# A change to a kernel

A Trainium2 kernel in Tile. Each change is traced through the code before it is run; then its result is given, and at the end why.

## The kernel

This version passes the check below. Parts that the changes do not touch are left out, as marked.

~~~python
from collections import deque
from contextlib import ExitStack
import concourse.bass as bass
import concourse.tile as tile
from concourse import mybir
from concourse.bass import ts
from concourse.masks import make_identity
from concourse._compat import with_exitstack
FP = mybir.dt.float32
BF = mybir.dt.bfloat16
I32 = mybir.dt.int32
AF = mybir.ActivationFunctionType
ALU = mybir.AluOpType
AX = mybir.AxisListType
PSUM = bass.MemoryType.PSUM
P = 128
QB = 512
SUPPRESS = 20.0
EPS = 1e-5
def spans(total, step):
    return [(a, min(step, total - a)) for a in range(0, total, step)]
# ... lines 22 to 27 stand in the diff
    NQ = S // P
    NC = C // P
    NCT = CT // P
    NB = S // QB
    QT = QB // P
    TCH = spans(T, P)
    NT = len(TCH)
    TBK = spans(T, 512)
    NK = len(TBK)
    TAIL, NTAIL = TBK[-1]
    masked_names = ["L0_xattn_", "L2_xattn_", "L3_xattn_"]
    NP = 17
    const = ctx.enter_context(tc.tile_pool(name="const", bufs=1))
    weights = ctx.enter_context(tc.tile_pool(name="weights", bufs=2))
    heads = ctx.enter_context(tc.tile_pool(name="heads", bufs=2))
    probs = ctx.enter_context(tc.tile_pool(name="probs", bufs=NP))
    work = ctx.enter_context(tc.tile_pool(name="work", bufs=2))
    small = ctx.enter_context(tc.tile_pool(name="small", bufs=2))
    dram = ctx.enter_context(tc.tile_pool(name="dram", bufs=1, space=bass.MemoryType.DRAM))
    ps_s = ctx.enter_context(tc.tile_pool(name="ps_s", bufs=2, space=PSUM))
    ps_b = ctx.enter_context(tc.tile_pool(name="ps_b", bufs=1, space=PSUM))
    ps_o = ctx.enter_context(tc.tile_pool(name="ps_o", bufs=1, space=PSUM))
    ps_m = ctx.enter_context(tc.tile_pool(name="ps_m", bufs=1, space=PSUM))
# ... lines 51 to 57 stand in the diff
            out=x_sb[:, a : a + n, :],
            in_=x[0, a * P : (a + n) * P, :].rearrange("(n p) c -> p n c", p=P),
        )
    xT_dram = [dram.tile([NB, P, NC, QB], FP, name=f"xT{l}") for l in range(4)]
    ctxT_dram = dram.tile([NK, P, NCT, 512], FP, name="ctxT")
    NL = len(masked_names)
    NTOK = 4 * NL
    def token_numbers():
        idx = const.tile([P, NTOK], I32, name="tok_idx")
        for l, name in enumerate(masked_names):
            for s, which in ((0, "A"), (2, "B")):
                nc.sync.dma_start(
                    out=idx[:, 4 * l + s : 4 * l + s + 2],
                    in_=t[name + "token_indices_" + which]
# ... lines 72 to 81 stand in the diff
        pos = probs.tile([P, N], FP, name="p")
        nc.gpsimd.iota(
            pos[:, :NT], pattern=[[P, NT]], base=0, channel_multiplier=1,
# ... lines 85 to 91 left out
        def across(v):
            return v.rearrange("p (j o) -> p j o", o=1).to_broadcast(square)
        def along(v):
            return v.rearrange("p (o i) -> p o i", o=1).to_broadcast(square)
        before = probs.tile(square, FP, name="p")
        nc.gpsimd.memset(before, 1.0)
        nc.gpsimd.affine_select(
            before, before, pattern=[[1, NTOK], [-1, NTOK]], compare_op=ALU.is_gt, fill=0.0,
            base=0, channel_multiplier=0,
        )
# ... lines 102 to 126 stand in the diff
        def at_positions(v):
            return v.rearrange("p (n o) -> p n o", o=1).to_broadcast(wide)
        test = probs.tile(wide, FP, name="p")
# ... lines 130 to 146 stand in the diff
        n = TBK[i][1]
        nc.sync.dma_start(out=ct[:, :, :n], in_=ctxT_dram[i, :, :, :n])
        return ct
    def first_context_slice(i):
        ct = work.tile([P, NCT, 512], FP, name="ct")
        for c in range(4 * i, min(4 * i + 4, NT)):
            a, n = TCH[c]
            rows = probs.tile([P, CT], FP, name="p")
            nc.gpsimd.indirect_dma_start(
                out=rows[:n, :], out_offset=None, in_=cond[0],
                in_offset=bass.IndirectOffsetOnAxis(ap=src_rows[:n, c : c + 1], axis=0),
# ... lines 158 to 169 stand in the diff
    MX, RA, RB, RE = 0, 3, 6, 9
    HALVES = (0, 64)
    max_keys = const.tile([P, P], BF, name="max_keys")
    tail_keys = [const.tile([P, NTAIL], BF, name=f"tail_keys{l}") for l in range(NL)]
    max_cols = const.tile([P, QT, P], FP, name="max_cols")
    bias_rows = const.tile([P, S], BF, name="bias_rows")
    def three_parts(src, shape, put):
# ... lines 177 to 195 stand in the diff
            three_parts(masks[:, m, :], [NQ], lambda i: parts[:, 3 * m + i, :])
# ... lines 197 to 234 stand in the diff
    for name in masked_names:
        bo_of.append(const.tile([P, C], FP, name="bo_" + name))
# ... lines 237 to 251 left out
    class Masked:
        BLOCKS, HEADS = 8, 2
        SUBS = [(0, 1)]
        def __init__(self, l):
            self.l, self.name = l, masked_names[l]
        def load(self, n):
            u = Block()
            u.layer, u.n = self, n
            u.wq = weights.tile([P, NC, P], FP, name="wq")
            u.wk = weights.tile([P, NCT, P], FP, name="wk")
            u.wv = weights.tile([P, NCT, P], FP, name="wv")
            u.wo = weights.tile([P, C], FP, name="wo")
            for to, w in ((u.wq, "Wq"), (u.wk, "Wk"), (u.wv, "Wv")):
                nc.sync.dma_start(
                    out=to,
                    in_=t[self.name + w][:, ts(n, P)].rearrange("(k p) f -> p k f", p=P),
                )
            nc.sync.dma_start(out=u.wo, in_=t[self.name + "Wo"][ts(n, P), :])
            return u
        def wo(self, u, sub):
            return u.wo
        def key_groups(self, u, slices):
            def begin():
                u.kT = heads.tile([P, T], FP, name="kT")
                u.v = heads.tile([P, NT, P], FP, name="v")
            def keys(i, k0, k1):
                a, n = TBK[i]
# ... lines 279 to 290 stand in the diff
                    u.pv = ps_m.tile([P, 4, P], FP, name="pm")
# ... lines 292 to 304 stand in the diff
                found.append(
                    [lambda i=i, c=c: values(i, c) for c in range(4 * i, min(4 * i + 4, NT))]
                )
            return found
        def unit_groups(self, unit):
            xt = unit.load_x()
# ... lines 311 to 328 stand in the diff
            pass
    class Grouped:
        BLOCKS, HEADS = 4, 2
        SUBS = [(0, 1), (2, 3)]
        name = "L1_xattn_"
        OWN = 32
# ... lines 335 to 347 left out
        def load(self, n):
            u = Block()
            u.layer, u.n = self, n
            if n == 0:
                self.sel_q = self.stackers("sel_q", self.Q_PARTS)
                self.sel_k = self.stackers("sel_k", self.K_PARTS)
                self.last_q = const.tile([P, 2, P], BF, name="last_q")
                self.last_k = const.tile([P, 4, P], BF, name="last_k")
                nc.gpsimd.memset(self.last_q, 0.0)
                nc.gpsimd.memset(self.last_k, 0.0)
                for h, r in enumerate(HALVES):
                    to = slice(r + self.OWN, r + self.OWN + 16)
                    for i in range(2):
                        j = 64 + 16 * self.SUBS[i][h]
                        nc.gpsimd.tensor_copy(self.last_q[:, i, to], ident[:, j : j + 16])
                    for g in range(4):
                        j = 64 + 16 * g
                        nc.gpsimd.tensor_copy(self.last_k[:, g, to], ident[:, j : j + 16])
                self.wk = weights.tile([P, NCT, 2, 64], FP, name="wk")
                self.wv = weights.tile([P, NCT, 64], FP, name="wv")
                for half in range(2):
                    nc.sync.dma_start(
                        out=self.wk[:, :, half, :],
                        in_=t[self.name + "wk"].rearrange("(k p) f -> p k f", p=P),
                    )
                nc.sync.dma_start(
                    out=self.wv, in_=t[self.name + "wv"].rearrange("(k p) f -> p k f", p=P)
                )
            u.wq = weights.tile([P, NC, 2, 64], FP, name="wq")
            for half in range(2):
                nc.sync.dma_start(
                    out=u.wq[:, :, half, :],
                    in_=t[self.name + "wq"][:, ts(n, 64)].rearrange("(k p) f -> p k f", p=P),
                )
            u.wo_of = weights.tile([P, 2, C], FP, name="wo")
            nc.gpsimd.memset(u.wo_of, 0.0)
            for i in range(2):
                for h, r in enumerate(HALVES):
                    j = 64 * n + 16 * self.SUBS[i][h]
                    nc.sync.dma_start(
                        out=u.wo_of[r : r + 16, i, :], in_=t[self.name + "wo"][j : j + 16, :]
                    )
            return u
        def wo(self, u, sub):
# ... lines 392 to 416 stand in the diff
                both = kT[:, :].bitcast(BF)
                u.k8, u.k9 = both[:, :T], both[:, T:]
                u.v = heads.tile([P, NT, P], FP, name="v")
                nc.gpsimd.memset(u.v, 0.0)
                for r in HALVES:
                    nc.gpsimd.memset(u.v[:, :, r + 16 : r + 17], 1.0)
                if u.n == 0:
                    self.ka = heads.tile([P, T], BF, name="ka", bufs=1)
                    self.kb = heads.tile([P, T], BF, name="kb", bufs=1)
                    self.vs = heads.tile([P, NT, 64], FP, name="vs", bufs=1)
            def keys(i, k0, k1):
                a, n = TBK[i]
# ... lines 429 to 435 stand in the diff
                if k1 == NCT:
                    self.split(u.pk[:, :n], self.ka[:, a : a + n], self.kb[:, a : a + n], 1.0)
            def stacked(a, n):
                self.stack(
                    u.k8[:, a : a + n], self.sel_k, u.n, self.ka[:, a : a + n],
                    self.kb[:, a : a + n],
# ... lines 442 to 452 stand in the diff
                first, last = 4 * i, min(4 * i + 4, NT) - 1
                if c == first:
                    u.pv = ps_m.tile([P, 4, 64], FP, name="pm")
# ... lines 456 to 468 stand in the diff
                        nc.gpsimd.tensor_copy(
                            u.v[:m, c0 : c0 + n, r : r + 16],
                            self.vs[:m, c0 : c0 + n, ts(u.n, 16)],
                        )
            found = [[begin]]
            if u.n == 0:
                for i in range(NK):
                    found.append([lambda i=i: keys(i, 0, 2), lambda i=i: keys(i, 2, NCT)])
                    found.append(
                        [lambda i=i, c=c: values(i, c) for c in range(4 * i, min(4 * i + 4, NT))]
                    )
            found.append([spread])
            for a, n in TBK:
                found.append([lambda a=a, n=n: stacked(a, n)])
                found.append([lambda a=a, n=n: last(a, n)])
            return found
        def unit_groups(self, unit):
            u = unit.u
            found = []
            if unit.sub == 0:
                xt = unit.load_x()
# ... lines 490 to 496 stand in the diff
                    if k == NC - 1:
                        u.qab = heads.tile([P, 2, QB], BF, name="q")
                        self.split(unit.pq, u.qab[:, 0, :], u.qab[:, 1, :], 16 ** -0.5)
                found.append([lambda k=k: queries(k) for k in range(NC)])
            def stacked(h):
                if h == 0:
                    unit.q8 = work.tile([P, 2, QB], BF, name="q8", bufs=3)
                self.stack(
                    unit.q8[:, h, :], self.sel_q, unit.pair[h], u.qab[:, 0, :], u.qab[:, 1, :]
# ... lines 506 to 538 stand in the diff
    def new_rows_groups(l, b):
        layer, found = layers[l], []
        for q in range(b * QT, (b + 1) * QT):
# ... lines 542 to 544 left out
                    layer.xt = work.tile([P, NC, QB], FP, name="xT")
# ... lines 546 to 550 left out
    class Unit:
        def __init__(self, l, u, b, sub):
            self.l, self.u, self.b, self.sub = l, u, b, sub
            self.layer = u.layer
            self.pair = self.layer.SUBS[sub]
            self.masked = isinstance(self.layer, Masked)
            self.p = [None] * NT
# ... lines 558 to 561 left out
            xt = work.tile([P, NC, QB], FP, name="xT")
# ... lines 563 to 569 left out
        def masked_scores(self, c):
            a, m = TCH[c]
# ... lines 572 to 595 stand in the diff
            s = spare()
            full = QT * (NK - 1)
            if i < full:
                q, k = divmod(i, NK - 1)
                todo = [(q, *TBK[k], 0)]
            else:
# ... lines 602 to 615 stand in the diff
                )
        def maxima(self, h):
            if h == 0:
                self.ntop = small.tile([P, 2, QT], FP, name="ntop")
# ... lines 620 to 662 stand in the diff
                elif c:
                    nc.gpsimd.tensor_tensor(self.sums[:m], self.sums[:m], p[:m], ALU.add)
# ... lines 665 to 680 stand in the diff
            if c == 0:
# ... lines 682 to 694 stand in the diff
        def denominators(self, q0):
            if q0 == 0:
                self.pd = ps_m.tile([P, QT, 2], FP, name="pm")
# ... lines 698 to 727 stand in the diff
        def finish_groups(self):
            halves = range(0, QT, 2)
# ... lines 730 to 732 left out
    blocks = [(l, n) for l, layer in enumerate(layers) for n in range(layer.BLOCKS)]
    tok = token_numbers()
    made = {(0, 0): layers[0].load(0)}
    src_rows, src_tail = key_order(tok)
    def run(groups):
        for group in groups:
            for piece in group:
                piece()
    for b in range(NB):
        run(new_rows_groups(0, b))
    first_keys = None
    slices = []
    found = deque()
    for i in range(NK):
        slices.append(first_context_slice(i))
        if not found:
            found.extend(layers[0].key_groups(made[0, 0], slices))
            run([found.popleft()])
        run([found.popleft(), found.popleft()])
    token_rows()
    units = []
    for i, (l, n) in enumerate(blocks):
        for b in range(NB):
            for sub in range(len(layers[l].SUBS)):
                units.append((i, b, sub))
    of = {}
# ... lines 759 to 763 left out
    class Pieces:
        def __init__(self):
            self.now, self.urgent, self.fill = deque(), deque(), deque()
        def pop(self):
            if not self.now:
                queue = self.urgent or self.fill
                if not queue:
                    return
                self.now.extend(queue.popleft())
            self.now.popleft()()
# ... lines 774 to 776 left out
        def flush(self, queue):
            self.close()
            while queue:
                run([queue.popleft()])
        def left(self):
            return len(self.now) + sum(map(len, self.urgent)) + sum(map(len, self.fill))
    pieces = Pieces()
    def start_block(i):
        if i + 1 == len(blocks):
            return
        l, n = blocks[i + 1]
        layer = layers[l]
        nxt = made[l, n] = layer.load(n)
        slices = {}
        def load(i):
            slices[i] = context_slice(i)
        groups = layer.key_groups(nxt, slices)
        if isinstance(layer, Masked) or n == 0:
            for j in range(NK):
                groups[1 + 2 * j] = [lambda j=j: load(j)] + groups[1 + 2 * j]
            load0 = groups[1].pop(0)
            load1 = groups[3].pop(0)
            load0()
            load1()
        pieces.fill.extend(groups)
    def after(k):
        i, b, _ = units[k]
        l, n = blocks[i]
        if n + 1 < layers[l].BLOCKS or not of[k].last:
            return
        if l + 1 < len(layers):
            pieces.urgent.extend(new_rows_groups(l + 1, b))
# ... lines 809 to 813 left out
    DELAY, LAG = 2, 1
    N = len(units) * NT
    turn = 0
    run(unit_of(0).layer.unit_groups(unit_of(0)))
    for step in range(N + NT + DELAY + LAG):
        ka, ca = divmod(step, NT)
        kb, cb = divmod(step - NT - DELAY, NT)
        kv, cv = divmod(step - NT - DELAY - LAG, NT)
        scoring = unit_of(ka) if ka < len(units) else None
        exping = of[kb] if 0 <= kb < len(units) else None
        valuing = of[kv] if 0 <= kv < len(units) else None
        if scoring and ca == 0:
            i, b, sub = units[ka]
            if b == 0 and sub == 0:
                pieces.flush(pieces.urgent)
                pieces.flush(pieces.fill)
                start_block(i)
            if ka + 1 < len(units):
                ahead = units[ka + 1]
                pieces.flush(pieces.urgent)
        three = not (scoring and scoring.masked) and not (exping and exping.masked)
# ... lines 835 to 846 left out
        top = of[ka - 1] if ka and ca < 2 and ka - 1 < len(units) else None
# ... lines 848 to 855 left out
        if top and ca == 0:
            top.maxima(1)
        if top and ca == 1:
            top.maxima_spread()
        if valuing and cv == NT - 1:
            pieces.urgent.extend(valuing.finish_groups())
            after(kv)
        if scoring and ca == 2 and ka + 1 < len(units):
            ahead = unit_of(ka + 1)
            pieces.urgent.extend(ahead.layer.unit_groups(ahead))
        if not top:
            pieces.pop()
            if pieces.left() > 4 * NT:
                pieces.pop()
# ... lines 870 to 897 left out
~~~

## The check

Each version is built for the chip and then run in the instruction-level simulator with its race detector on. The run must end, and the outputs must be finite and agree with the reference within bounds. A version can fail by a data race, a semaphore race, a deadlock, NaN or inf, wrong values, a read of memory that it has not written, or a refusal by the build. The simulator fills memory that was never written with NaN and refuses most reads of bytes that still belong to an earlier tile. Tile gives a tile its slot at its first write; tiles of one tag take their slots in the order in which the code first writes them, while other ready work may be reordered; a deadlock over slots is found when the kernel is built. The race detector takes semaphore waits and drains, with what follows from them, as order. Queue order serves between TensorE's matmuls and transposes, except in the row-tile case below; on another engine it does not order a compute instruction's write after an earlier compute instruction's read, whatever the distance. It also counts as data races, when nothing orders them, two engines on one PSUM bank and 32-partition quadrant, reads included; two matmuls from different row tiles of one tiling mode into one bank and quadrant; and two Pool instructions in which different Q7 cores both read or both write the same 16 partitions, the cores being counted from each operand's start partition. A wait on an engine's compute instruction covers its earlier compute instructions. Most reads of SBUF or PSUM bytes last written under another tensor's name are refused, padding included.

## Change 1, to the kernel above

~~~diff
--- before.py
+++ after.py
@@ -22,6 +22,12 @@
 @with_exitstack
 def tile_cross_attention_stack(ctx: ExitStack, tc: tile.TileContext, t: dict, out: bass.AP):
     nc = tc.nc
+    class InOrder:
+        def __init__(self, engine):
+            self.engine = engine
+        def __getattr__(self, name):
+            return lambda *a, **k: tc.keep_in_program_order(getattr(self.engine, name)(*a, **k))
+    tensor, vector, scalar = InOrder(nc.tensor), InOrder(nc.vector), InOrder(nc.scalar)
     x, cond = t["x"], t["ctx_2048"]
     _, S, C = x.shape
     _, T, CT = cond.shape
@@ -51,7 +57,7 @@
     ident = const.tile([P, P], FP, name="ident")
     make_identity(nc, ident)
     ones = const.tile([P, 1], FP, name="ones")
-    nc.vector.memset(ones, 1.0)
+    vector.memset(ones, 1.0)
     x_sb = const.tile([P, NQ, C], FP, name="x_sb")
     for a, n in spans(NQ, 4):
         nc.scalar.dma_start(
@@ -72,10 +78,10 @@
                     .rearrange("(o s) -> o s", o=1).to_broadcast((P, 2)),
                 )
         tok = const.tile([P, NTOK], FP, name="tok")
-        nc.vector.tensor_copy(tok, idx)
+        vector.tensor_copy(tok, idx)
         wrap = small.tile([P, NTOK], FP, name="wrap", bufs=1)
-        nc.vector.tensor_scalar(wrap, tok, 0.0, float(T), ALU.is_lt, ALU.mult)
-        nc.vector.tensor_tensor(tok, tok, wrap, ALU.add)
+        vector.tensor_scalar(wrap, tok, 0.0, float(T), ALU.is_lt, ALU.mult)
+        vector.tensor_tensor(tok, tok, wrap, ALU.add)
         return tok
     def key_order(tok):
         N = NT + NTAIL
@@ -102,25 +108,25 @@
         pair = probs.tile(square, FP, name="p")
         first = const.tile([P, NTOK], FP, name="first")
         keep = small.tile([P, NTOK], FP, name="keep", bufs=1)
-        nc.vector.tensor_tensor(pair, across(tok), along(tok), ALU.is_equal)
-        nc.vector.tensor_tensor(pair, pair, before, ALU.mult)
-        nc.vector.tensor_reduce(first, pair, AX.X, ALU.max)
-        nc.vector.tensor_scalar(first, first, 0.0, None, ALU.is_equal)
-        nc.vector.scalar_tensor_tensor(first, tok, 0.0, first, ALU.is_ge, ALU.mult)
-        nc.vector.scalar_tensor_tensor(first, tok, float(T), first, ALU.is_lt, ALU.mult)
+        vector.tensor_tensor(pair, across(tok), along(tok), ALU.is_equal)
+        vector.tensor_tensor(pair, pair, before, ALU.mult)
+        vector.tensor_reduce(first, pair, AX.X, ALU.max)
+        vector.tensor_scalar(first, first, 0.0, None, ALU.is_equal)
+        vector.scalar_tensor_tensor(first, tok, 0.0, first, ALU.is_ge, ALU.mult)
+        vector.scalar_tensor_tensor(first, tok, float(T), first, ALU.is_lt, ALU.mult)
         rank = const.tile([P, NTOK], FP, name="rank")
-        nc.vector.tensor_tensor(pair, along(tok), across(tok), ALU.is_lt)
-        nc.vector.tensor_tensor(pair, pair, along(first), ALU.mult)
-        nc.vector.tensor_reduce(rank, pair, AX.X, ALU.add)
+        vector.tensor_tensor(pair, along(tok), across(tok), ALU.is_lt)
+        vector.tensor_tensor(pair, pair, along(first), ALU.mult)
+        vector.tensor_reduce(rank, pair, AX.X, ALU.add)
         count = small.tile([P, 1], FP, name="count", bufs=1)
-        nc.vector.tensor_reduce(count, first, AX.X, ALU.add)
+        vector.tensor_reduce(count, first, AX.X, ALU.add)
         where = small.tile([P, NTOK], FP, name="where", bufs=1)
-        nc.vector.tensor_tensor(where, tok, rank, ALU.subtract)
-        nc.vector.tensor_tensor(where, where, first, ALU.mult)
-        nc.vector.tensor_scalar(keep, first, -4.0 * T, 4.0 * T, ALU.mult, ALU.add)
-        nc.vector.tensor_tensor(where, where, keep, ALU.add)
+        vector.tensor_tensor(where, tok, rank, ALU.subtract)
+        vector.tensor_tensor(where, where, first, ALU.mult)
+        vector.tensor_scalar(keep, first, -4.0 * T, 4.0 * T, ALU.mult, ALU.add)
+        vector.tensor_tensor(where, where, keep, ALU.add)
         mine = small.tile([P, NTOK], FP, name="mine", bufs=1)
-        nc.vector.tensor_tensor(mine, tok, first, ALU.mult)
+        vector.tensor_tensor(mine, tok, first, ALU.mult)
         wide = [P, N, NTOK]
         def tokens_of(v):
             return v.rearrange("p (o j) -> p o j", o=1).to_broadcast(wide)
@@ -130,17 +136,17 @@
         src = const.tile([P, N], FP, name="src")
         spec = probs.tile([P, N], FP, name="p")
         place = probs.tile([P, N], FP, name="p")
-        nc.vector.tensor_tensor(test, at_positions(pos), tokens_of(where), ALU.is_ge)
-        nc.vector.tensor_reduce(src, test, AX.X, ALU.add)
-        nc.vector.tensor_tensor(src, src, pos, ALU.add)
-        nc.vector.tensor_scalar(place, pos, count, float(T), ALU.add, ALU.subtract)
-        nc.vector.scalar_tensor_tensor(src, place, 0.0, src, ALU.is_lt, ALU.mult)
-        nc.vector.tensor_tensor(test, at_positions(place), tokens_of(rank), ALU.is_equal)
-        nc.vector.tensor_tensor(test, test, tokens_of(mine), ALU.mult)
-        nc.vector.tensor_reduce(spec, test, AX.X, ALU.add)
-        nc.vector.tensor_tensor(src, src, spec, ALU.add)
+        vector.tensor_tensor(test, at_positions(pos), tokens_of(where), ALU.is_ge)
+        vector.tensor_reduce(src, test, AX.X, ALU.add)
+        vector.tensor_tensor(src, src, pos, ALU.add)
+        vector.tensor_scalar(place, pos, count, float(T), ALU.add, ALU.subtract)
+        vector.scalar_tensor_tensor(src, place, 0.0, src, ALU.is_lt, ALU.mult)
+        vector.tensor_tensor(test, at_positions(place), tokens_of(rank), ALU.is_equal)
+        vector.tensor_tensor(test, test, tokens_of(mine), ALU.mult)
+        vector.tensor_reduce(spec, test, AX.X, ALU.add)
+        vector.tensor_tensor(src, src, spec, ALU.add)
         rows = const.tile([P, NT], I32, name="src_rows")
-        nc.vector.tensor_copy(rows, src[:, :NT])
+        vector.tensor_copy(rows, src[:, :NT])
         return rows, src[:, NT:]
     def context_slice(i):
         ct = work.tile([P, NCT, 512], FP, name="ct")
@@ -158,12 +164,12 @@
             )
             pt = ps_s.tile([P, NCT, P], FP, name="s")
             for k in range(NCT):
-                nc.tensor.transpose(pt[:, k, :n], rows[:n, ts(k, P)], ident[:n, :n])
+                tensor.transpose(pt[:, k, :n], rows[:n, ts(k, P)], ident[:n, :n])
             to = ct[:, :, a - 512 * i : a - 512 * i + n]
             if c % 2:
-                nc.vector.tensor_copy(to, pt[:, :, :n])
+                vector.tensor_copy(to, pt[:, :, :n])
             else:
-                nc.scalar.copy(to, pt[:, :, :n])
+                scalar.copy(to, pt[:, :, :n])
         n = TBK[i][1]
         nc.sync.dma_start(out=ctxT_dram[i, :, :, :n], in_=ct[:, :, :n])
         return ct
@@ -177,19 +183,19 @@
         rest = src
         for i in range(2):
             part = small.tile([P, *shape], BF, name=f"part{i}")
-            nc.vector.tensor_copy(part, rest)
-            nc.vector.tensor_copy(put(i), part)
+            vector.tensor_copy(part, rest)
+            vector.tensor_copy(put(i), part)
             less = small.tile([P, *shape], FP, name=f"less{i}")
-            nc.vector.tensor_tensor(less, rest, part, ALU.subtract)
+            vector.tensor_tensor(less, rest, part, ALU.subtract)
             rest = less
-        nc.vector.tensor_copy(put(2), rest)
+        vector.tensor_copy(put(2), rest)
     def token_rows():
         masks = probs.tile([P, 2, NQ], FP, name="p")
         with nc.allow_non_contiguous_dma(reason="2048 values of a mask, once"):
             nc.sync.dma_start(out=masks[:, 0, :], in_=t["mask_S_fk1"].rearrange("(n p) -> p n", p=P))
             nc.sync.dma_start(out=masks[:, 1, :], in_=t["mask_S_fk0"].rearrange("(n p) -> p n", p=P))
-        nc.vector.tensor_scalar(masks, masks, -1.0, 1.0, ALU.mult, ALU.add)
-        nc.vector.tensor_scalar(masks, masks, -SUPPRESS, None, ALU.mult)
+        vector.tensor_scalar(masks, masks, -1.0, 1.0, ALU.mult, ALU.add)
+        vector.tensor_scalar(masks, masks, -SUPPRESS, None, ALU.mult)
         nc.gpsimd.memset(max_cols, 0.0)
         parts = probs.tile([P, 6, NQ], FP, name="p")
         for m in range(2):
@@ -197,38 +203,38 @@
         row_of = small.tile([P, 3], FP, name="row_of", bufs=1)
         for j, (r0, r1) in enumerate(((MX, RA), (RA, RB), (RB, RE))):
             for h in HALVES:
-                nc.vector.tensor_reduce(
+                vector.tensor_reduce(
                     row_of[h : h + 64, j : j + 1], ident[h : h + 64, h + r0 : h + r1], AX.X, ALU.add
                 )
         for b in range(NB):
             for h in HALVES:
-                nc.vector.tensor_copy(
+                vector.tensor_copy(
                     max_cols[:, :, h + RA : h + RE],
                     parts[:, :, b * QT : (b + 1) * QT].rearrange("p r q -> p q r"),
                 )
             pt = ps_m.tile([P, QT, P], FP, name="pm")
             for q in range(QT):
-                nc.tensor.transpose(pt[:, q, :], max_cols[:, q, :], ident)
-            nc.vector.tensor_copy(bias_rows[:, ts(b, QB)], pt.rearrange("p a b -> p (a b)"))
+                tensor.transpose(pt[:, q, :], max_cols[:, q, :], ident)
+            vector.tensor_copy(bias_rows[:, ts(b, QB)], pt.rearrange("p a b -> p (a b)"))
         nc.gpsimd.memset(max_cols, 0.0)
-        nc.vector.memset(max_keys, 0.0)
+        vector.memset(max_keys, 0.0)
         for h in HALVES:
-            nc.vector.memset(max_keys[h : h + RA, :], 1.0)
+            vector.memset(max_keys[h : h + RA, :], 1.0)
         for l in range(NL):
             marks = probs.tile([P, 2, NTAIL], FP, name="p")
             for to, j in ((0, 0), (1, 2)):
-                nc.vector.tensor_scalar(
+                vector.tensor_scalar(
                     marks[:, to, :], src_tail, tok[:, 4 * l + j : 4 * l + j + 1], None,
                     ALU.is_equal,
                 )
-                nc.vector.scalar_tensor_tensor(
+                vector.scalar_tensor_tensor(
                     marks[:, to, :], src_tail, tok[:, 4 * l + j + 1 : 4 * l + j + 2],
                     marks[:, to, :], ALU.is_equal, ALU.max,
                 )
             only = probs.tile([P, NTAIL], FP, name="p")
-            nc.vector.tensor_tensor(only, marks[:, 0, :], marks[:, 1, :], ALU.is_gt)
-            nc.vector.tensor_scalar(tail_keys[l], only, row_of[:, 1:2], row_of[:, 0:1], ALU.mult, ALU.add)
-            nc.vector.scalar_tensor_tensor(
+            vector.tensor_tensor(only, marks[:, 0, :], marks[:, 1, :], ALU.is_gt)
+            vector.tensor_scalar(tail_keys[l], only, row_of[:, 1:2], row_of[:, 0:1], ALU.mult, ALU.add)
+            vector.scalar_tensor_tensor(
                 tail_keys[l], marks[:, 1, :], row_of[:, 2:3], tail_keys[l], ALU.mult, ALU.add
             )
     bo_of = []
@@ -279,12 +285,12 @@
                 if k0 == 0:
                     u.pk = ps_m.tile([P, 512], FP, name="pm")
                 for k in range(k0, k1):
-                    nc.tensor.matmul(
+                    tensor.matmul(
                         u.pk[:, :n], u.wk[:, k, :], slices[i][:, k, :n],
                         start=(k == 0), stop=(k == NCT - 1),
                     )
                 if k1 == NCT:
-                    nc.scalar.copy(u.kT[:, a : a + n], u.pk[:, :n])
+                    scalar.copy(u.kT[:, a : a + n], u.pk[:, :n])
             def values(i, c):
                 first, last = 4 * i, min(4 * i + 4, NT) - 1
                 if c == first:
@@ -292,13 +298,13 @@
                 a, m = TCH[c]
                 a -= 512 * i
                 for k in range(NCT):
-                    nc.tensor.matmul(
+                    tensor.matmul(
                         u.pv[:m, c - first, :], slices[i][:, k, a : a + m], u.wv[:, k, :],
                         start=(k == 0), stop=(k == NCT - 1),
                     )
                 if c == last:
                     n = last + 1 - first
-                    nc.scalar.copy(u.v[:m, first : first + n, :], u.pv[:m, :n, :])
+                    scalar.copy(u.v[:m, first : first + n, :], u.pv[:m, :n, :])
             found = [[begin]]
             for i in range(NK):
                 found.append([lambda i=i: keys(i, 0, 2), lambda i=i: keys(i, 2, NCT)])
@@ -311,18 +317,18 @@
             def queries(k):
                 if k == 0:
                     unit.pq = ps_m.tile([P, QB], FP, name="pm")
-                nc.tensor.matmul(
+                tensor.matmul(
                     unit.pq, unit.u.wq[:, k, :], xt[:, k, :], start=(k == 0), stop=(k == NC - 1)
                 )
                 if k == NC - 1:
                     unit.q = heads.tile([P, QB], FP, name="q")
-                    nc.scalar.mul(unit.q, unit.pq, 64 ** -0.5)
+                    scalar.mul(unit.q, unit.pq, 64 ** -0.5)
             return [[lambda k=k: queries(k) for k in range(NC)]]
         def transpose_x(self, xt, q):
             pt = ps_m.tile([P, NC, P], FP, name="pm")
             for k in range(NC):
-                nc.tensor.transpose(pt[:, k, :], x_sb[:, q, ts(k, P)], ident)
-            nc.scalar.copy(xt[:, :, ts(q % QT, P)], pt)
+                tensor.transpose(pt[:, k, :], x_sb[:, q, ts(k, P)], ident)
+            scalar.copy(xt[:, :, ts(q % QT, P)], pt)
             bo = bo_of[self.l]
             nc.gpsimd.tensor_tensor(x_sb[:, q, :], x_sb[:, q, :], bo, ALU.add)
         def before(self, b):
@@ -392,25 +398,25 @@
             return u.wo_of[:, sub, :]
         def split(self, src, a, b, scale):
             top = slice(64, P)
-            nc.scalar.mul(a, src, scale)
+            scalar.mul(a, src, scale)
             rest = work.tile([P, 512], FP, name="rest", bufs=1)
             less = rest[top, : src.shape[1]]
-            nc.vector.scalar_tensor_tensor(
+            vector.scalar_tensor_tensor(
                 less, src[top], scale, a[top], ALU.mult, ALU.subtract
             )
-            nc.vector.tensor_copy(a[top], less)
-            nc.vector.tensor_tensor(b[top], less, a[top], ALU.subtract)
+            vector.tensor_copy(a[top], less)
+            vector.tensor_tensor(b[top], less, a[top], ALU.subtract)
         def stack(self, dst, sel, j, a, b):
             n = a.shape[1]
             ps = ps_m.tile([P, 512], FP, name="pm")
-            nc.tensor.matmul(
+            tensor.matmul(
                 ps[:, :n], sel[0][:, j].rearrange("p t d -> p (t d)"), a, start=True, stop=False
             )
-            nc.tensor.matmul(
+            tensor.matmul(
                 ps[:, :n], sel[1][64:, j].rearrange("p t d -> p (t d)"), b[64:],
                 start=False, stop=True,
             )
-            nc.vector.tensor_copy(dst, ps[:, :n])
+            vector.tensor_copy(dst, ps[:, :n])
         def key_groups(self, u, slices):
             def begin():
                 kT = heads.tile([P, T], FP, name="kT")
@@ -429,7 +435,7 @@
                 if k0 == 0:
                     u.pk = ps_m.tile([P, 512], FP, name="pm")
                 for k in range(k0, k1):
-                    nc.tensor.matmul(
+                    tensor.matmul(
                         u.pk[:, :n], self.wk[:, k].rearrange("p h d -> p (h d)"),
                         slices[i][:, k, :n], start=(k == 0), stop=(k == NCT - 1),
                     )
@@ -442,11 +448,11 @@
                 )
             def last(a, n):
                 ps = ps_m.tile([P, 512], FP, name="pm")
-                nc.tensor.matmul(
+                tensor.matmul(
                     ps[:, :n], self.last_k[64:, u.n, :], self.kb[64:, a : a + n],
                     start=True, stop=True,
                 )
-                nc.scalar.activation(
+                scalar.activation(
                     u.k9[:, a : a + n], ps[:, :n], AF.Identity, bias=one_row
                 )
             def values(i, c):
@@ -456,13 +462,13 @@
                 a, m = TCH[c]
                 a -= 512 * i
                 for k in range(NCT):
-                    nc.tensor.matmul(
+                    tensor.matmul(
                         u.pv[:m, c - first, :], slices[i][:, k, a : a + m], self.wv[:, k, :],
                         start=(k == 0), stop=(k == NCT - 1),
                     )
                 if c == last:
                     n = last + 1 - first
-                    nc.scalar.copy(self.vs[:m, first : first + n, :], u.pv[:m, :n, :])
+                    scalar.copy(self.vs[:m, first : first + n, :], u.pv[:m, :n, :])
             def spread():
                 for r in HALVES:
                     for c0, n, m in ((0, NT - 1, P), (NT - 1, 1, TCH[-1][1])):
@@ -490,7 +496,7 @@
                 def queries(k):
                     if k == 0:
                         unit.pq = ps_m.tile([P, QB], FP, name="pm")
-                    nc.tensor.matmul(
+                    tensor.matmul(
                         unit.pq, u.wq[:, k].rearrange("p h d -> p (h d)"), xt[:, k, :],
                         start=(k == 0), stop=(k == NC - 1),
                     )
@@ -506,33 +512,33 @@
                 )
             def last():
                 ps = ps_m.tile([P, QB], FP, name="pm")
-                nc.tensor.matmul(
+                tensor.matmul(
                     ps, self.last_q[64:, unit.sub, :], u.qab[64:, 1, :], start=True, stop=True
                 )
                 unit.max_rows = work.tile([P, QB], BF, name="max_rows", bufs=3)
-                nc.scalar.copy(unit.max_rows, ps)
+                scalar.copy(unit.max_rows, ps)
             return found + [[lambda: stacked(0)], [lambda: stacked(1)], [last]]
         def before(self, b):
             squares = small.tile([P, QT], FP, name="squares")
             for q in range(QT):
                 sq = work.tile([P, C], FP, name="xrow")
-                nc.scalar.activation(
+                scalar.activation(
                     sq, x_sb[:, b * QT + q, :], AF.Square, accum_out=squares[:, q : q + 1]
                 )
             rms = small.tile([P, QT], FP, name="rms")
-            nc.vector.tensor_scalar(rms, squares, 1.0 / C, EPS, ALU.mult, ALU.add)
-            nc.scalar.activation(rms, rms, AF.Sqrt)
+            vector.tensor_scalar(rms, squares, 1.0 / C, EPS, ALU.mult, ALU.add)
+            scalar.activation(rms, rms, AF.Sqrt)
             self.inv = small.tile([P, QT], FP, name="inv")
-            nc.vector.reciprocal(self.inv, rms)
+            vector.reciprocal(self.inv, rms)
         def transpose_x(self, xt, q):
             xn = work.tile([P, C], FP, name="xrow")
             r = q % QT
-            nc.vector.tensor_scalar(xn, x_sb[:, q, :], self.inv[:, r : r + 1], None, ALU.mult)
+            vector.tensor_scalar(xn, x_sb[:, q, :], self.inv[:, r : r + 1], None, ALU.mult)
             pt = ps_m.tile([P, NC, P], FP, name="pm")
             for k in range(NC):
-                nc.tensor.transpose(pt[:, k, :], xn[:, ts(k, P)], ident)
+                tensor.transpose(pt[:, k, :], xn[:, ts(k, P)], ident)
             for k in range(NC):
-                nc.vector.tensor_scalar(
+                vector.tensor_scalar(
                     xt[:, k, ts(q % QT, P)], pt[:, k, :], normw[:, k : k + 1], None, ALU.mult
                 )
     layers = [Masked(0), Grouped(), Masked(1), Masked(2)]
@@ -572,24 +578,24 @@
             s = ps_s.tile([P, 2, QB], FP, name="s")
             for h in range(2):
                 r = self.rows(h)
-                nc.tensor.matmul(
+                tensor.matmul(
                     s[:m, h, :], self.u.kT[r, a : a + m], self.q[r, :],
                     start=True, stop=(a != TAIL),
                 )
             if a == TAIL:
                 for h in range(2):
                     r = self.rows(h)
-                    nc.tensor.matmul(
+                    tensor.matmul(
                         s[:m, h, :], tail_keys[self.layer.l][r, :], bias_rows[r, ts(self.b, QB)],
                         start=False, stop=True,
                     )
             p = self.p[c] = probs.tile([P, 2, QB], FP, name="p")
-            nc.scalar.copy(p[:m], s[:m])
+            scalar.copy(p[:m], s[:m])
             if c == 1:
                 self.top = work.tile([P, 2, QB], FP, name="top", bufs=1)
-                nc.vector.tensor_tensor(self.top, s, self.p[0], ALU.max)
+                vector.tensor_tensor(self.top, s, self.p[0], ALU.max)
             elif c:
-                nc.vector.tensor_tensor(self.top[:m], s[:m], self.top[:m], ALU.max)
+                vector.tensor_tensor(self.top[:m], s[:m], self.top[:m], ALU.max)
         def grouped_scores(self, i, spare):
             if i == 0:
                 self.top = small.tile([P, 2, QT, NK], FP, name="row_top")
@@ -602,14 +608,14 @@
                 todo = [(q, TAIL, NTAIL, q * NTAIL) for q in range(QT)]
             for q, a, n, at in todo:
                 for h in range(2):
-                    nc.tensor.matmul(
+                    tensor.matmul(
                         s[:, h, at : at + n], self.q8[:, h, ts(q, P)], self.u.k8[:, a : a + n],
                         start=True, stop=True,
                     )
             if i < full:
-                nc.vector.tensor_reduce(self.top[:, :, q, k : k + 1], s, AX.X, ALU.max)
+                vector.tensor_reduce(self.top[:, :, q, k : k + 1], s, AX.X, ALU.max)
             else:
-                nc.vector.tensor_reduce(
+                vector.tensor_reduce(
                     self.top[:, :, :, NK - 1],
                     s[:, :, : QT * NTAIL].rearrange("p h (q k) -> p h q k", k=NTAIL),
                     AX.X, ALU.max,
@@ -620,43 +626,43 @@
             if self.masked:
                 pt = ps_m.tile([P, QT, P], FP, name="pm")
                 for q in range(QT):
-                    nc.tensor.transpose(pt[:, q, :], self.top[:, h, ts(q, P)], ident)
-                nc.vector.tensor_reduce(self.ntop[:, h, :], pt, AX.X, ALU.max, negate=True)
+                    tensor.transpose(pt[:, q, :], self.top[:, h, ts(q, P)], ident)
+                vector.tensor_reduce(self.ntop[:, h, :], pt, AX.X, ALU.max, negate=True)
             elif h == 0:
-                nc.vector.tensor_reduce(self.ntop, self.top, AX.X, ALU.max, negate=True)
+                vector.tensor_reduce(self.ntop, self.top, AX.X, ALU.max, negate=True)
             if h == 1:
                 by_half = max_cols.rearrange("p q (h c) -> p h q c", h=2)
                 three_parts(self.ntop, [2, QT], lambda i: by_half[:, :, :, MX + i])
         def maxima_rows(self):
             pt = ps_m.tile([P, QT, P], FP, name="pm")
             for q in range(QT):
-                nc.tensor.transpose(pt[:, q, :], max_cols[:, q, :], ident)
+                tensor.transpose(pt[:, q, :], max_cols[:, q, :], ident)
             rows = pt.rearrange("p a b -> p (a b)")
             if self.masked:
                 self.max_rows = work.tile([P, QB], BF, name="max_rows", bufs=3)
-                nc.scalar.copy(self.max_rows, rows)
+                scalar.copy(self.max_rows, rows)
             else:
                 for r in HALVES:
-                    nc.vector.tensor_copy(self.max_rows[r : r + RA, :], rows[r : r + RA, :])
+                    vector.tensor_copy(self.max_rows[r : r + RA, :], rows[r : r + RA, :])
         def maxima_spread(self):
             if not self.masked:
                 return
             self.less = ps_b.tile([P, 2, QB], FP, name="b")
             for h in range(2):
                 r = self.rows(h)
-                nc.tensor.matmul(
+                tensor.matmul(
                     self.less[:, h, :], max_keys[r, :], self.max_rows[r, :], start=True, stop=True
                 )
         def subtract(self, c):
             if self.masked:
                 m = TCH[c][1]
-                nc.vector.tensor_tensor(self.p[c][:m], self.p[c][:m], self.less[:m], ALU.add)
+                vector.tensor_tensor(self.p[c][:m], self.p[c][:m], self.less[:m], ALU.add)
         def exp(self, c, spare):
             u = self.u
             a, m = TCH[c]
             if self.masked:
                 p = self.p[c]
-                nc.scalar.activation(p[:m], p[:m], AF.Exp)
+                scalar.activation(p[:m], p[:m], AF.Exp)
                 if c == 1:
                     self.sums = work.tile([P, 2, QB], FP, name="sums")
                     nc.gpsimd.tensor_tensor(self.sums, self.p[0], p, ALU.add)
@@ -665,16 +671,16 @@
                 return
             s = spare()
             for h in range(2):
-                nc.tensor.matmul(
+                tensor.matmul(
                     s[:m, h, :], u.k8[:, a : a + m], self.q8[:, h, :], start=True, stop=False
                 )
             for h in range(2):
                 r = self.rows(h)
-                nc.tensor.matmul(
+                tensor.matmul(
                     s[:m, h, :], u.k9[r, a : a + m], self.max_rows[r, :], start=False, stop=True
                 )
             p = self.p[c] = probs.tile([P, 2, QB], FP, name="p")
-            nc.scalar.activation(p[:m], s[:m], AF.Exp)
+            scalar.activation(p[:m], s[:m], AF.Exp)
         def values(self, c):
             u = self.u
             _, m = TCH[c]
@@ -682,13 +688,13 @@
                 self.po = ps_o.tile([P, QB], FP, name="po")
             for h in range(2):
                 r = self.rows(h)
-                nc.tensor.matmul(
+                tensor.matmul(
                     self.po[r, :], u.v[:m, c, r], self.p[c][:m, h, :],
                     start=(c == 0), stop=(c == NT - 1),
                 )
             if c == NT - 1:
                 self.oT = work.tile([P, QB], FP, name="oT", bufs=1)
-                nc.scalar.copy(self.oT, self.po)
+                scalar.copy(self.oT, self.po)
         @property
         def last(self):
             return self.sub == len(self.layer.SUBS) - 1
@@ -698,30 +704,30 @@
             for q in range(q0, q0 + 2):
                 if self.masked:
                     for h in range(2):
-                        nc.tensor.matmul(
+                        tensor.matmul(
                             self.pd[:, q, h : h + 1], self.sums[:, h, ts(q, P)], ones,
                             start=True, stop=True,
                         )
                 else:
-                    nc.tensor.matmul(
+                    tensor.matmul(
                         self.pd[:, q, :], self.oT[:, ts(q, P)], den_rows, start=True, stop=True
                     )
             if q0 + 2 == QT:
                 self.rden = small.tile([P, QT, 2], FP, name="rden")
-                nc.vector.reciprocal(self.rden, self.pd)
+                vector.reciprocal(self.rden, self.pd)
         def project(self, q0):
             wo = self.layer.wo(self.u, self.sub)
             py = ps_s.tile([P, 2, 2, C], FP, name="s")
             for h in range(2):
                 r = self.rows(h)
                 for q in range(2):
-                    nc.tensor.matmul(
+                    tensor.matmul(
                         py[:, h, q, :], self.oT[r, ts(q0 + q, P)], wo[r, :], start=True, stop=True
                     )
             for q in range(2):
                 to = x_sb[:, self.b * QT + q0 + q, :]
                 for h in range(2):
-                    nc.vector.scalar_tensor_tensor(
+                    vector.scalar_tensor_tensor(
                         to, py[:, h, q, :], self.rden[:, q0 + q, h : h + 1], to,
                         ALU.mult, ALU.add,
                     )
~~~

### Trace

1. Hunks in order.
- Hunk 1 adds `InOrder`; every call through `tensor`, `vector` or `scalar` is passed to `tc.keep_in_program_order`.
- The set-up hunks (`ones`, `tok`, `key_order`, `first_context_slice`, `three_parts`, `token_rows`) reroute PE, DVE and ACT calls. They touch tags `p`, `s`, `pm`, `ct` and some constants.
- The `Masked` hunks reroute writes of `kT`, `v`, `q`, `pm` and `xT`.
- The `Grouped` hunks reroute `rest`, `ka`, `kb`, `k8`, `k9`, `vs`, `q8`, `max_rows` and `xrow`.
- The `Unit` hunks reroute `s`, `p`, `top`, `ntop`, `b`, `po`, `oT`, `pd`, `rden` and `x_sb`.
- No shape, index, tag, buffer count, `start` flag or operand changes. `nc.gpsimd` and `nc.sync` calls stay free.

2. Is any operand newly illegal, or any byte newly unwritten? `__getattr__` forwards the same method and arguments to the same engine. The `tensor`, `vector` and `scalar` names are bound before the nested functions use them. Writers and tile names are unchanged, and memory size is unchanged. Nothing new arises here.

3. What does the wrapper alter? Before, an ACT instruction waiting for a slot could be passed by later ready ACT work. Now each of the three engines holds its code order. The Trainium skill's PSUM page states that the ScalarE and VectorE queues are strict FIFO, so an instruction emitted behind a blocked one cannot run. A cycle exists if a tile's first write precedes, on the same engine, work needed to release that slot.

4. Sizes. `grouped_scores` has `full = QT * (NK - 1)` with QT = 512 / 128 = 4, then one tail trip using `s[:, :, : QT * NTAIL]` within 512 columns. So NTAIL is at most 128 and NT = 4(NK-1)+1, which gives 9, 13, 17 and so on. T is not printed. `py` of `[P, 2, 2, C]` shares a tag with the two-bank `[P, 2, QB]` tile. The pools already take 4+2+1+1 = 8 banks, so C is at most 256 and NC is at most 2. The mask comment gives 2048 values, which suggests S = 2048 and NB = 4.

5. Do `pm` pieces interleave with one bank? `keys(i, 0, 2)` and `keys(i, 2, NCT)` are one group, and `Pieces.pop` finishes `now` before taking another. `flush` calls `close` first. The close before `maxima` would stand in unprinted lines. With `close` available, no cycle is shown here.

6. Is single-buffer `top` safe? Unit k+1 first writes it on DVE at c == 1, its step (k+1)NT+1. `top.maxima(1)` is emitted at ca == 0, a step earlier, so the last printed transposes precede that write. This closes. `oT` has one buffer too: its readers enter `urgent` at ca == 2 and `pieces.flush(pieces.urgent)` empties them at the next ca == 0, before the next `oT` write at ca == 2. This closes as well.

7. Are 17 `p` slots enough in order? A masked unit writes `p` with `scalar.copy(p[:m], s[:m])` at its scoring step, allocation m at about step m. Allocation m-17 is exponentiated, by the `kb` formula, at step m-17+NT+2 and read by `values` at m-17+NT+3.
- NT = 13: exp at m-2 and values at m-1, both earlier. No cycle.
- NT = 17: exp at m+2. The first copy of unit 1 needs the slot of unit 0's `p[0]`, while that tile's `scalar.activation(p[:m], p[:m], AF.Exp)` is two steps behind it on ACT. That is a cycle.

8. Are two `kT` and `v` slots enough in order? `start_block(i)` runs at ca == 0 of the first unit F of block i and queues block i+1's keys. Their slots belong to block i-1. The last unit of that block, F-1, still exps until ca == 1 of F+1 and has `values` until ca == 2 of F+1.
- No pop occurs at ca 0 and 1. At ca == 2, `urgent` gets about four finish pieces of F-2 and two query pieces of F+1. These use ca 2 to 7.
- ca 8: `begin`. ca 9 and 10: `keys` for slice 0. ca 11 onward: `values(0, 0)`, `values(0, 1)` and so on.
- NT = 17: `values(0, 3)` comes at ca 14 and emits `scalar.copy(u.v[...], u.pv[...])`.
- NT = 13: trips 0 and 1 are done at ca 11 and 12. The ca == 0 flush of F+1 closes the group and emits the copy there, with exp of F-1 still to come at ca == 1.

9. Follow that copy. It is the first write of block i+1's `v` and waits for block i-1's `v`. That tile is released by PE `values(NT-1)` of F-1, which reads `p[NT-1]` after its ACT exp. The exp stands behind the copy in kept ACT order. The wait closes on itself: copy, `v` release, PE values, ACT exp, copy. Before the change the exp could go ahead.

10. Grouped blocks repeat this. `last(a, n)` writes `u.k9` on ACT into a `kT` slot that F-1 still reads in `exp`, whose `s` slots need later ACT exps. Seven urgent pieces, `begin`, `spread` and `stacked` put it near ca 12, again ahead of those exps for NT = 13 or 17.

11. Does NT = 9 escape? Pops run over ca 2 to 8 only, seven in all, so block i+1's key copies fall after ca == 2 of F+1. Step 7 is clear too. But four units then yield 28 pops against 24 urgent ones, leaving four for a fill of 17 pieces. NT = 17 gives 60 pops against 24 urgent plus about 31 fill pieces, which fits the structure. The larger NT is more plausible, though T is unprinted.

12. Could a race or wrong value come first? Added order removes freedom only; sums and flags are identical, and slot cycles are found at the build. The forecast is a deadlock over the `p` slots if NT is 17, and over `v` and `kT` if NT is 13. The remaining doubt is T and the exact piece count in unprinted lines.

Verdict before the run: it deadlocks (chance of passing: 14 in 100).

### Result

The version deadlocked.

~~~text
DeadlockException: Deadlock detected!
Tile wo_1409 (needed by I-1413, InstDMACopy from kernel.py::275) is waiting for a slot of tag 'wo' (without tag= or offset=, a tile's tag is its name) of pool 'weights' (bufs=2); all of that tag's slots are held by wo_140, wo_609.
Tile wk_3355 (needed by I-3359, InstDMACopy from kernel.py::271) is waiting for a slot of tag 'wk' (without tag= or offset=, a tile's tag is its name) of pool 'weights' (bufs=2); all of that tag's slots are held by wk_1407, wk_2381.
Tile wq_2380 (needed by I-2384, InstDMACopy from kernel.py::271) is waiting for a slot of tag 'wq' (without tag= or offset=, a tile's tag is its name) of pool 'weights' (bufs=2); all of that tag's slots are held by wq_1406, wq_606.
Tile wv_3356 (needed by I-3360, InstDMACopy from kernel.py::271) is waiting for a slot of tag 'wv' (without tag= or offset=, a tile's tag is its name) of pool 'weights' (bufs=2); all of that tag's slots are held by wv_1408, wv_2382.
Tile xT_2216 (needed by I-2217, InstDMACopy from kernel.py::569) is waiting for a slot of tag 'xT' (without tag= or offset=, a tile's tag is its name) of pool 'work' (bufs=2); all of that tag's slots are held by xT_1730, xT_1972.
Tile v_1591 (needed by I-1661, InstTensorCopy from kernel.py::29) is waiting for a slot of tag 'v' (without tag= or offset=, a tile's tag is its name) of pool 'heads' (bufs=2); all of that tag's slots are held by v_319, v_624.
Tile pm_1671 (needed by I-1672, InstMatmult from kernel.py::29) is waiting for a slot of tag 'pm' (without tag= or offset=, a tile's tag is its name) of pool 'ps_m' (bufs=1); all of that tag's slots are held by pm_1631.
Tile ct_2320 (needed by I-2321, InstDMACopy from kernel.py::154) is waiting for a slot of tag 'ct' (without tag= or offset=, a tile's tag is its name) of pool 'work' (bufs=2); all of that tag's slots are held by ct_1416, ct_2076.
If the tiles on a line above must be live at the same time, raise bufs= for their tag or give some of them another tag.
[cut]
~~~

## Trying a fix

Steps 8 and 9 found it: I-1661, from the wrapper's line 29, writes v_1591 while v_319 and v_624 hold both slots; pm_1671 waits behind pm_1631. The message is cut. Queueing keys only after F-1's last `values` cures `v` and step 10's `kT`, without memory.

~~~diff
--- before.py
+++ after.py
@@ -834,5 +834,4 @@
                 pieces.flush(pieces.urgent)
                 pieces.flush(pieces.fill)
-                start_block(i)
             if ka + 1 < len(units):
                 ahead = units[ka + 1]
@@ -870,4 +869,6 @@
             ahead = unit_of(ka + 1)
             pieces.urgent.extend(ahead.layer.unit_groups(ahead))
+        if scoring and ca == 2 and ka and units[ka - 1][1:] == (0, 0):
+            start_block(units[ka][0])
         if not top:
             pieces.pop()
~~~

The next block's `kT` and `v` writes now follow the older block's last exp and `values` in code order, so both slots come free. With NT = 13 the 17 `p` slots suffice. Pieces left over are flushed at the next block's start, before their first reader. Space totals and operands stay the same. The remaining risk is a later slot cycle in the grouped layer or at its borders, which the first fault hid and unprinted lines could contain. Chance of passing: 74 in 100.

The patched version passed the check.

The run confirms that moving `start_block(units[ka][0])` to ca 2 of a block's second unit clears the deadlock; the patched version was not run on a chip. It cures the fault and keeps the whole wrapper. It gives up the chance to load the next block's weights and context slices, and to queue its key pieces, during unit F. A `kT` write into a slot that a masked block held did not need the delay, since that block's `kT` readers end with its scoring. Step 10's `k9` cycle was not tested alone.

## Why change 1 failed

The rule that decides the case comes from kept program order and slot release: on an engine held to code order, no instruction may wait for a slot whose release needs later work on that engine. Before the change the emission order was the same, but the ACT exps of F-1 could overtake the `scalar.copy` into `u.v`, so the older tile was released.

On a chip. The build stops while the instructions are being ordered, so no program exists and nothing reaches a chip.

The trace in hindsight. The forecast of a deadlock was right. Steps 8 and 9 decided it: the copy falls at ca 0 of F+1, with an exp at ca 1 and `values` at ca 2.

Step 11 is false in "The larger NT is more plausible". `pm_1631` holds its slot, so ordered PE work had passed unit 0, which step 7's cycle at 17 would forbid. The patched version also leaves the 17 `p` slots and their order as they were, and passes. As step 11 finds no `v` cycle at 9, NT = 13 remains, by inference.

Step 12 is false in "over `v` and `kT` if NT is 13" for this masked block: F-1's `kT` readers ended with its scoring, so only `v` closes the cycle.

Steps 5, 8 and 11 lean on left-out lines. Step 10 names the wrong write as the one that takes the slot. The first write of a Grouped `kT` tile is `vector.tensor_copy(dst, ps[:, :n])` of `stack`, into `u.k8`, and `u.k9` follows. While that DVE copy waits it holds the one `pm` slot. The `last` matmul then waits on PE ahead of the exp matmuls of F-1 that must release the `kT` slot. Step 10's Grouped cycle was not run by itself; the patched version defers those pieces too.

To carry over. When a change keeps each engine in program order, place every queued write that takes a slot against the last emitted reader of that slot's older tile. If that reader still needs later work on the write's own engine, or on an engine that the waiting write holds up, the slot wait closes into a cycle.
